# A change to a kernel

A Trainium2 kernel in raw Bass. Each change is traced through the code before it is run; then its result is given, and at the end why.

## The inputs

The reference program's inputs, by name, type and shape:

~~~text
x: float32 [4, 512, 512]
ctx_1024: float32 [4, 512, 256]
mask_BxS2_bf1: bool [4, 512]
L0_xattn_Wq: float32 [128, 256]
L0_xattn_bq: float32 [128]
L0_xattn_Wk: float32 [128, 256]
L0_xattn_bk: float32 [128]
L0_ffn_gate_w: float32 [8, 512]
L0_ffn_expert_fc1: float32 [8, 352, 512]
L0_ffn_expert_fc2: float32 [8, 352, 512]
L0_ffn_expert_proj: float32 [8, 512, 352]
L0_ffn_shared_fc1: float32 [1408, 512]
L0_ffn_shared_fc2: float32 [1408, 512]
L0_ffn_shared_proj: float32 [512, 1408]
L0_ffn_shared_gate_w: float32 [1, 512]
L1_xattn_Wq: float32 [512, 2048]
L1_xattn_Wk: float32 [256, 1024]
L1_xattn_Wv: float32 [256, 1024]
L1_xattn_Wo: float32 [2048, 512]
L1_ffn_SU_ug: float32 [512]
L1_ffn_SU_dp: float32 [2048]
L1_ffn_Wscale_ug: float32 [4096]
L1_ffn_Wscale_dp: float32 [512]
L1_ffn_W_up: float32 [2048, 512]
L1_ffn_W_gate: float32 [2048, 512]
L1_ffn_W_down: float32 [512, 2048]
~~~

## The kernel

This version passes the check below. Parts that the changes do not touch are left out, as marked.

~~~python
import math
from contextlib import ExitStack
import numpy as np
import concourse.bass as bass
from concourse import mybir
F32 = mybir.dt.float32
F32R = mybir.dt.float32r
U8 = mybir.dt.uint8
I32 = mybir.dt.int32
ALU = mybir.AluOpType
ACT = mybir.ActivationFunctionType
AX = mybir.AxisListType
P = 128
B, S, C = 4, 512, 512
# ... lines 15 to 42 left out
    def __init__(self, eng, sem, n=0):
        self.eng, self.sem, self.n = eng, sem, n
# ... lines 45 to 75 left out
def ln_buffers(sb, sem, xn, R=None, xT=None):
# ... lines 77 to 84 left out
def ln_gpsimd(pool, R, shift=None):
# ... lines 86 to 88 left out
    def rstd(b):
        t = slice(TT * b, TT * b + TT)
        pool.wait_ge(R.stats_done, TT * (b + 1))
        ch.link(pool.tensor_scalar(R.veps[:, t], R.mv[:, t, 1], EPS, None, ALU.add))
# ... lines 93 to 145 left out
        sb, _, sem = scope(nc, top, "moe")
# ... lines 147 to 194 left out
    def sem(n):
        return ctx.enter_context(nc.semaphore(f"{name}_{n}"))
    return sb, ps, sem
def shared_buffers(nc, ctx, G):
    sb, _, sem = scope(nc, ctx, "moe")
# ... lines 200 to 211 left out
def split_shared_hi(act, G, j, raw, hi, loads):
    act.wait_ge(G.raw_loaded[j], 16 * loads)
    for part in range(3):
        c = slice(part * C, (part + 1) * C)
        act.activation(hi[:, c], raw[:, c], ACT.Copy).then_inc(G.w_hi, 1)
def split_shared_lo(eng, G, at, raw, hi, lo):
    for part in range(3):
        c = slice(part * C, (part + 1) * C)
        eng.wait_ge(G.w_hi, at * 3 + part + 1)
        eng.wait_ge(G.w_ready, at * 3 + part)
# ... lines 222 to 228 left out
def channel_attention(nc, io, G):
# ... lines 230 to 240 left out
    with ExitStack() as ctx:
        sb, ps, sem = scope(nc, ctx, "ca")
# ... lines 243 to 282 left out
        M = Bag()
        M.wk_loaded = sem("wk_loaded")
        M.zeros_ready = sem("zeros_ready")
        M.wk_hi = sem("wk_hi")
        M.wk_ready = sem("wk_ready")
        M.key_done = sem("key_done")
        M.key_out = sem("key_out")
        M.ident_loaded = sem("ident_loaded")
        M.small_loaded = sem("small_loaded")
        M.const_loaded = sem("const_loaded")
        M.w_hi = sem("w_hi")
        M.w_ready = sem("w_ready")
        M.ctx_hi = sem("ctx_hi")
        M.ctx_ready = sem("ctx_ready")
        M.had_ready = sem("had_ready")
        M.qk_done = sem("qk_done")
        M.qk_hi = sem("qk_hi")
        M.qk_ready = sem("qk_ready")
        M.s_done = sem("s_done")
        M.max_ready = sem("max_ready")
        M.exp_done = sem("exp_done")
        M.norm_ready = sem("norm_ready")
        M.a_turned = sem("a_turned")
        M.a_hi = sem("a_hi")
        M.a_ready = sem("a_ready")
        M.x_done = sem("x_done")
        M.x_added = sem("x_added")
        M.chain = sem("chain")
        M.wd_scaled = sem("wd_scaled")
        M.wd_hi = sem("wd_hi")
        M.wd_ready = sem("wd_ready")
        M.wd_done = sem("wd_done")
        M.wd_out = sem("wd_out")
# ... lines 316 to 329 left out
        with nc.Block() as block:
# ... lines 331 to 507 left out
            def _(dve):
# ... lines 509 to 511 left out
                def qk_low(b, js=(0, 1)):
                    for j in js:
                        dve.wait_ge(M.qk_hi, 2 * b + j + 1)
                        dve.scalar_tensor_tensor(out=qkl[b % 2][:, j, :], in0=psQ[j][:], scalar=bias[:, j:j + 1],
                                                 in1=f32(qkh[b % 2][:, j, :]), op0=ALU.add,
# ... lines 517 to 536 left out
                def add_x(t):
                    dve.wait_ge(M.x_done, t + 1)
                    dve.tensor_tensor(x[:, t, :], sum_bank(t)[:], x[:, t, :], ALU.add).then_inc(M.x_added, 1)
# ... lines 540 to 692 left out
def shared_expert(nc, io, G):
    NG, GC, LAST = 3, GROUP, 3
    XN = 2 * SUBS
    STEPS = B * GC
    COUNT_STEP, MARK_STEPS, FILL_STEPS = 7, (1, 4), (3, 6)
    LINKS = 2
    with ExitStack() as ctx:
        sb, ps, sem = scope(nc, ctx, "moe")
# ... lines 701 to 708 left out
        hhi = [sb(f"hidden_hi{i}", [P, S], F32R) for i in range(2)]
# ... lines 710 to 717 left out
        M = Bag()
        M.w_hi, M.w_ready, raw_loaded, xn_stored = G.w_hi, G.w_ready, G.raw_loaded, G.xn_stored
        M.fold_loaded = sem("fold_loaded")
        M.fold_stored = sem("fold_stored")
        M.gate_done = sem("gate_done")
        M.up_done = sem("up_done")
        M.silu_done = sem("silu_done")
        M.hidden_steps = sem("hidden_steps")
        M.hidden_ready = sem("hidden_ready")
        M.hidden_free = sem("hidden_free")
        M.y_added = sem("y_added")
        M.const_loaded = sem("const_loaded")
        M.stored = sem("stored")
        M.prep = sem("prep")
        M.prep_pool = sem("prep_pool")
        M.prep_pe = sem("prep_pe")
        M.prep_act = sem("prep_act")
# ... lines 735 to 779 left out
        M.routed = sem("routed")
        M.counted = sem("counted")
        M.route_chain = sem("route_chain")
        M.counts_ready = sem("counts_ready")
        M.hot_ready = sem("hot_ready")
        M.table_summed = sem("table_summed")
        M.table_taken = sem("table_taken")
# ... lines 787 to 818 left out
        with nc.Block() as block:
# ... lines 820 to 839 left out
            def _(pool):
# ... lines 841 to 847 left out
                for k in range(C // FOLD):
# ... lines 849 to 853 left out
                    for st in range(4):
                        src = fold[st % 2][:].rearrange("p (a two b) c -> p a two (b c)", two=2, b=1 << st)
                        dst = fold[1 - st % 2][:].rearrange("p (a two b) c -> p a two (b c)", two=2, b=1 << st)
                        pool.tensor_tensor(dst[:, :, 0, :], src[:, :, 0, :], src[:, :, 1, :], ALU.add).then_inc(M.prep_pool, 1)
# ... lines 858 to 867 left out
            def _(act):
# ... lines 869 to 889 left out
                def body(g, gc, which):
                    for s in range(B * gc):
# ... lines 892 to 899 left out
                        act.wait_ge(M.hidden_ready, g * STEPS + s + 1)
# ... lines 901 to 923 left out
            def _(dve):
                def split_lo(g, j):
                    for part in range(3):
                        c = slice(part * C, (part + 1) * C)
                        dve.wait_ge(M.w_hi, (g * GC + j) * 3 + part + 1)
# ... lines 929 to 931 left out
                dve.tensor_tensor(x[:, NT - 1, :], G.last_sum[:], x[:, NT - 1, :], ALU.add).then_inc(M.y_added, 1)
                dve.sem_inc(M.hidden_ready, 2)
# ... lines 934 to 936 left out
                def rank_experts(q):
# ... lines 938 to 948 left out
                    rt.link(dve.tensor_tensor(beats[:], beats[:], ties[:], ALU.add))
                    rt.link(dve.reduce_sum(rank[:, t, :], beats[:], axis=AX.X))
                def choose():
# ... lines 952 to 955 left out
                    dve.tensor_tensor(chosen[:], first[0][:], first[1][:], ALU.add).then_inc(M.routed, 1)
# ... lines 957 to 962 left out
                def place_tiles():
# ... lines 964 to 966 left out
                    rt.link(dve.tensor_scalar(load[:], load[:], float(P - 1), None, ALU.add))
# ... lines 968 to 973 left out
                    rt.link(dve.scalar_tensor_tensor(out=odd[:], in0=big, scalar=-float(SUBS), in1=small,
                                                     op0=ALU.mult, op1=ALU.add))
                    rt.link(dve.reduce_sum(odds, odd[:], axis=AX.X))
                    rt.link(dve.tensor_scalar(odds, odds, SMALLS + 0.5, None, ALU.is_gt))
                    rt.link(dve.tensor_tensor(big[:, E - 1:E], big[:, E - 1:E], odds, ALU.add))
                    before(start[:, 0, :], big)
                    rt.link(dve.tensor_tensor(end[:, 0, :], start[:, 0, :], big, ALU.add))
# ... lines 981 to 983 left out
                    rt.link(dve.scalar_tensor_tensor(out=small, in0=whole[:], scalar=-float(SUBS), in1=small,
                                                     op0=ALU.mult, op1=ALU.add))
                    rt.link(dve.tensor_scalar(small, small, 0.0, None, ALU.max))
                    before(start[:, 1, :], small)
                    rt.link(dve.tensor_scalar(start[:, 1, :], start[:, 1, :], float(BIGS), None, ALU.add))
                    rt.link(dve.tensor_tensor(end[:, 1, :], start[:, 1, :], small, ALU.add))
                def place_slots():
# ... lines 991 to 999 left out
                    rt.link(dve.tensor_scalar(start[:, 1, :], start[:, 1, :], float(P), float(BIGS * (SLOTS - P)), ALU.mult, ALU.add))
                    rt.link(dve.tensor_tensor(start[:, 1, :], start[:, 1, :], whole[:], ALU.subtract))
                    rt.link(dve.tensor_tensor(start[:, 1, :], start[:, 1, :], start[:, 0, :], ALU.subtract))
                    rt.link(dve.tensor_tensor(slot[:], slot[:], start[:, 0, :].unsqueeze(1).broadcast_to([P, NT, E]), ALU.add))
                    rt.link(dve.tensor_tensor(later[:], later[:], start[:, 1, :].unsqueeze(1).broadcast_to([P, NT, E]), ALU.mult))
                    rt.link(dve.tensor_tensor(slot[:], slot[:], later[:], ALU.add))
# ... lines 1006 to 1024 left out
                def mark_rows(k):
                    for part, t in zip(at_low, (slice(0, HEAD), slice(HEAD, NT))):
                        n = t.stop - t.start
                        rt.link(dve.tensor_tensor(part, low_f[:, t].unsqueeze(2).broadcast_to([P, n, P]),
                                                  upto.unsqueeze(1).broadcast_to([P, n, P]), ALU.is_equal))
                    dve.sem_inc(M.hot_ready, 1)
                def take_table(k):
# ... lines 1032 to 1035 left out
                    else:
                        dve.wait_ge(M.table_taken, 1)
                        dve.tensor_tensor(G.slot_token[:], bank[:, 0:TABLE], table[:], ALU.add).then_inc(M.table_taken, 1)
# ... lines 1039 to 1068 left out
                ch.link(dve.tensor_tensor(fold2[:], ident[0:2 * RG, 0:RG], ident[0:2 * RG, RG:2 * RG], ALU.add))
# ... lines 1070 to 1082 left out
                def body(g, gc, which):
                    def add_x(b):
                        dve.wait_ge(M.hidden_free, g * STEPS + (b + 1) * gc + 2)
                        for lt in range(TT):
# ... lines 1087 to 1089 left out
                            ins = dve.scalar_tensor_tensor(out=x[:, t, :], in0=psY[lt][:], scalar=sig[:, t:t + 1],
                                                           in1=x[:, t, :], op0=ALU.mult, op1=ALU.add)
                            ins.then_inc(M.y_added, 1)
                    for s in range(B * gc):
# ... lines 1094 to 1103 left out
                        dve.tensor_copy(hhi[s % 2][:], hid[:]).then_inc(M.hidden_steps, 1)
                        dve.wait_ge(M.hidden_steps, n + LINKS)
                        dve.tensor_tensor(hlo[s % 2][:], hid[:], f32(hhi[s % 2][:]), ALU.subtract).then_inc(M.hidden_ready, 1)
# ... lines 1107 to 1139 left out
            def _(pe):
# ... lines 1141 to 1188 left out
                def down_step(g, gc, s, which):
                    b, j = divmod(s, gc)
                    at = g * STEPS + s
                    pe.wait_ge(M.hidden_ready, at + 3)
                    if j == 0:
                        pe.wait_ge(M.y_added, (g * B + b) * TT + 1)
                    for lt in range(TT):
                        m = slice(lt * P, (lt + 1) * P)
                        last = product(pe, psY[lt][:], (hhi[s % 2][:, m], hlo[s % 2][:, m]),
# ... lines 1198 to 1275 left out
def sparse_experts(nc, io, G):
    GATE, UP, DOWN = 0, KC * F_MOE, 2 * KC * F_MOE
    widths = [min(P, F_MOE - f * P) for f in range(FCH)]
    with ExitStack() as ctx:
        sb, ps, sem = scope(nc, ctx, "ex")
# ... lines 1281 to 1289 left out
        hh = sb("hidden_hi", [P, FCH, SLOTS], F32R)
# ... lines 1291 to 1297 left out
        M = Bag()
        gu_loaded, down_loaded, rows_loaded = G.gate_up_loaded, G.down_loaded, G.rows_loaded
        y_stored = G.y_stored
        M.mask_loaded = sem("mask_loaded")
        M.second_gate_loaded = sem("second_gate_loaded")
        M.tail_added = sem("tail_added")
        M.gu_hi = sem("gate_up_hi")
        M.gu_ready = sem("gate_up_ready")
        M.down_hi = sem("down_hi")
        M.down_ready = sem("down_ready")
        M.turned = sem("turned")
        M.x_hi = sem("x_hi")
        M.x_ready = sem("x_ready")
        M.h_done = sem("h_done")
        M.silu_done = sem("silu_done")
        M.prod_done = sem("prod_done")
        M.hT_done = sem("hidden_turned")
        M.hidden_hi = sem("hidden_hi")
        M.hidden_ready = sem("hidden_ready")
        M.y_done = sem("y_done")
        M.y_copied = sem("y_copied")
# ... lines 1319 to 1343 left out
        with nc.Block() as block:
# ... lines 1345 to 1378 left out
            def _(act):
# ... lines 1380 to 1399 left out
                def hidden_high(t):
                    act.wait_ge(M.hT_done, t.smalls + 1)
                    if t.j != LAST.j:
                        act.wait_ge(M.y_done, t.subs_before)
                    act.activation(small_hidden(t)[0], psX[:, 0:FCH * P].rearrange("p (f n) -> p f n", f=FCH),
                                   ACT.Copy).then_inc(M.hidden_hi, 1)
# ... lines 1406 to 1410 left out
                def body(t, which):
# ... lines 1412 to 1417 left out
                    if t.small:
                        act.wait_ge(M.h_done, t.h_before + 1)
                        act.wait_ge(M.prod_done, t.steps_before)
                        act.activation(silu[:, 0:F_MOE], psH[0][:, 0:F_MOE], ACT.Silu).then_inc(M.silu_done, 1)
                    else:
                        for f, w in enumerate(widths):
                            act.wait_ge(M.h_done, t.h_before + f + 1)
                            if which != "first":
                                act.wait_ge(M.prod_done, t.steps_before)
# ... lines 1427 to 1438 left out
                    if t.small:
                        hidden_high(t)
# ... lines 1441 to 1450 left out
            def _(dve):
# ... lines 1452 to 1464 left out
                def hidden_low(t):
                    dve.wait_ge(M.hidden_hi, t.steps_before + 1)
                    hi, lo = small_hidden(t)
                    dve.tensor_tensor(lo, psX[:, 0:FCH * P].rearrange("p (f n) -> p f n", f=FCH),
                                      f32(hi), ALU.subtract).then_inc(M.hidden_ready, 1)
                dve.sem_inc(M.gu_ready, 2)
                dve.sem_inc(M.x_ready, SUBS)
                for lt in range(TT):
                    t = NT - TT + lt
                    dve.scalar_tensor_tensor(out=G.x[:, t, :], in0=G.last_y[lt][:], scalar=G.sig[:, t:t + 1],
                                             in1=G.x[:, t, :], op0=ALU.mult, op1=ALU.add).then_inc(M.tail_added, 1)
                turned_low(FIRST_TILE.after(1))
                split_down(FIRST_TILE)
                def body(t, which):
# ... lines 1479 to 1482 left out
                    if t.small:
                        dve.wait_ge(M.silu_done, t.steps_before + 1)
                        dve.wait_ge(M.h_done, t.h_before + 2)
                        dve.wait_ge(M.hidden_ready, t.steps_before)
                        dve.tensor_tensor(prod[:, 0:F_MOE], psH[1][:, 0:F_MOE], silu[:, 0:F_MOE], ALU.mult).then_inc(M.prod_done, 1)
                    else:
                        for f, w in enumerate(widths):
                            dve.wait_ge(M.silu_done, t.steps_before + f + 1)
                            if which != "first":
                                dve.wait_ge(M.hidden_ready, t.steps_before)
                            dve.tensor_tensor(chunk(prod, f), psH[f][0:w, SLOTS:], chunk(silu, f), ALU.mult).then_inc(M.prod_done, 1)
# ... lines 1494 to 1500 left out
                    if t.j == LAST.j - 1:
                        dve.tensor_scalar(G.mask_bias[:], mask8[:], MASKED, -MASKED, ALU.mult, ALU.add)
                    if t.small:
                        hidden_low(t)
                    else:
                        for f, w in enumerate(widths):
                            dve.wait_ge(M.prod_done, t.steps_before + f + 1)
                            if which != "first":
                                dve.wait_ge(M.y_done, t.subs_before)
                            dve.tensor_copy(hh[0:w, f, :], chunk(prod, f)).then_inc(M.hidden_hi, 1)
                            dve.wait_ge(M.hidden_hi, t.steps_before + f + 1)
                            dve.tensor_tensor(hl[0:w, f, :], chunk(prod, f), f32(hh[0:w, f, :]), ALU.subtract).then_inc(M.hidden_ready, 1)
# ... lines 1513 to 1518 left out
            def _(pe):
# ... lines 1520 to 1526 left out
                def turn_hidden(t):
                    pe.wait_ge(M.prod_done, t.steps_before + 1)
                    pe.wait_ge(M.hidden_ready, t.steps_before)
# ... lines 1530 to 1532 left out
                def down(t, subs=None):
                    pe.wait_ge(M.hidden_ready, t.steps_before + t.steps)
# ... lines 1535 to 1544 left out
                def gate_up(t, which):
# ... lines 1546 to 1558 left out
                    for f, w in enumerate(widths):
                        if which == "first" and f == FCH - 1:
                            pe.wait_ge(M.tail_added, TT)
                        if second(t):
                            pe.wait_ge(M.prod_done, f + 1)
# ... lines 1564 to 1571 left out
                def body(t, which):
                    pe.wait_ge(M.gu_ready, t.n * 2 + 2)
                    pe.wait_ge(M.x_ready, t.subs_before + t.subs)
                    if which != "first" and not second(t):
                        pe.wait_ge(M.prod_done, t.steps_before)
# ... lines 1577 to 1618 left out
def cross_attention(nc, io, G, L):
# ... lines 1620 to 1624 left out
    with ExitStack() as ctx:
        sb, ps, sem = scope(nc, ctx, "xa")
# ... lines 1627 to 1665 left out
        M = Bag()
        kv_loaded = [sem(f"kv_loaded{i}") for i in range(2)]
        kv_stored = [sem(f"kv_stored{i}") for i in range(STAGES)]
        M.y_taken = sem("y_taken")
        M.y_chain = sem("y_chain")
        M.o_loaded = sem("o_loaded")
        M.wkv_ready = sem("wkv_ready")
        M.kv_done = sem("kv_done")
        M.kv_out = sem("kv_out")
        M.kv_hi = sem("kv_hi")
        M.kv_ready = sem("kv_ready")
        M.q_hi = sem("q_hi")
        M.q_ready = sem("q_ready")
        M.wo_hi = sem("wo_hi")
        M.wo_ready = sem("wo_ready")
        M.proj_done = sem("proj_done")
        M.proj_hi = sem("proj_hi")
        M.proj_ready = sem("proj_ready")
        M.s_done = sem("s_done")
        M.max_ready = sem("max_ready")
        M.exp_done = sem("exp_done")
        M.inv_ready = sem("inv_ready")
        M.norm_even = sem("norm_even")
        M.norm_odd = sem("norm_odd")
        M.p_turned = sem("p_turned")
        M.pt_hi = sem("pt_hi")
        M.pt_ready = sem("pt_ready")
        M.o_done = sem("o_done")
        M.x_added = sem("x_added")
        M.chain = sem("chain")
# ... lines 1696 to 1748 left out
        with nc.Block() as block:
# ... lines 1750 to 1989 left out
            def _(dve):
# ... lines 1991 to 2001 left out
                def masked_max(i, slot, b):
# ... lines 2003 to 2005 left out
                    dve.tensor_tensor_reduce(out=prob[slot][:], in0=psS[slot % 2][:], in1=maskb[:, b * S:(b + 1) * S],
                                             scale=-SCALE, scalar=3.4e38, op0=ALU.add, op1=ALU.min,
# ... lines 2008 to 2020 left out
                def add_x(pair, b, tt):
                    dve.wait_ge(M.o_done, pair * TT + tt + 1)
                    t = TT * b + tt
                    dve.tensor_tensor(x[:, t, :], psO[tt % 2][:], x[:, t, :], ALU.add).then_inc(M.x_added, 1)
                yc = Chain(dve, M.y_chain)
                def add_experts(t):
                    dve.wait_ge(y_loaded[t % RING], 32 * (t // RING + 1))
                    for k in range(2):
                        yc.link(dve.scalar_tensor_tensor(out=x[:, t, :], in0=y_rows[t % RING][k], scalar=G.weight[k][:, t:t + 1],
                                                         in1=x[:, t, :], op0=ALU.mult, op1=ALU.add))
# ... lines 2031 to 2320 left out
KEPT = 7
PAIR_BATCHES = ((0, 1), (2, 3))
FLUSH = ((10, NF - 1), (5, 10, NF - 1))
class Step:
    def __init__(self, kind, pair, j, batch):
        self.kind, self.pair, self.j, self.batch = kind, pair, j, batch
        self.tail = []
        self.pairs = self.event = 0
# ... lines 2329 to 2331 left out
def final_steps():
    steps = []
    for p, (a, b) in enumerate(PAIR_BATCHES):
        plain = 0 if p else PLAIN
        steps += [Step("plain", p, j, a) for j in range(plain)]
        kept = []
        for j in range(plain, NF):
            kept.append(len(steps))
            steps.append(Step("pair", p, j, a))
            if j in FLUSH[p] and not (plain and j == NF - 1):
                steps[-1].tail, kept = kept, []
        steps += [Step("plain", p, j, b) for j in range(plain)]
        if kept:
            steps[-1].tail = kept
    return steps
def final_events(steps):
    events = []
    for s, st in enumerate(steps):
        st.pairs = sum(r.kind == "pair" for r in steps[:s])
        st.event = len(events)
        events.append(Event(st.batch, st.j))
        for r in st.tail:
# ... lines 2354 to 2362 left out
STEPS = final_steps()
EVENTS = final_events(STEPS)
NSTEPS, NEVENTS = len(STEPS), len(EVENTS)
LAST_PLAIN = max(s for s, st in enumerate(STEPS) if st.kind == "plain")
TAILS = [r for st in STEPS for r in st.tail]
def is_pair(s):
    return s < NSTEPS and STEPS[s].kind == "pair"
def splits_before(s):
    return s + (STEPS[s].pairs if s < NSTEPS else len(TAILS))
# ... lines 2372 to 2374 left out
    sb, _, sem = scope(nc, ctx, "late")
# ... lines 2376 to 2426 left out
def row_fly(pool, L, t):
# ... lines 2428 to 2431 left out
    def butterfly(dst, src, view):
        src, dst = (v.rearrange(view, two=2, n=P) for v in (src, dst))
        pool.tensor_tensor(dst[:, :, 0, :], src[:, :, 0, :], src[:, :, 1, :], ALU.add).then_inc(L.flown, 1)
# ... lines 2435 to 2499 left out
def final_ffn(nc, io, G, L):
    with ExitStack() as ctx:
        sb, ps, sem = scope(nc, ctx, "ffn")
# ... lines 2503 to 2507 left out
        part = [sb(f"part{i}", [P, S], F32)[:] for i in range(2)]
        hhi = [sb(f"hidden_hi{i}", [P, S], F32R) for i in range(2)]
        hlo = [sb(f"hidden_lo{i}", [P, S], F32R) for i in range(2)]
        kept = [G.rows[:, i * S:(i + 1) * S] for i in range(KEPT - KEPT // 2)]
        kept += [G.wv_room[:, i * S:(i + 1) * S] for i in range(KEPT // 2)]
        part.append(G.wv_room[:, KEPT // 2 * S:(KEPT // 2 + 1) * S])
# ... lines 2514 to 2518 left out
        bank_p1 = bank_p7 = psU[1]
        bank_p2 = bank_p3 = psG[0]
        bank_p6 = bank_p4 = psU[0]
        bank_p5 = psG[1]
        X = Operands(L)
        up_s, gate_s = L.scales[:, 0, :], L.scales[:, 1, :]
        M = Bag()
        M.dn_hi = sem("down_hi")
        M.dn_ready = sem("down_ready")
        M.sums_taken = sem("sums_taken")
        M.sums_chain = sem("sums_chain")
        M.gate_done = sem("gate_done")
        M.step_done = sem("step_done")
        M.silu_done = sem("silu_done")
        M.prod_done = sem("prod_done")
        M.hidden_hi = sem("hidden_hi")
# ... lines 2535 to 2541 stand in the diff
        M.down_done = sem("down_done")
        M.y_done = sem("y_done")
        M.y_added = sem("y_added")
        M.stored = sem("stored")
        M.scaled = sem("scaled")
        M.x_hi = sem("x_hi")
        M.x_lo = sem("x_lo")
        M.t_odd = sem("t1_t2")
        M.t_even = sem("t3_t4")
        TURNS = {0: (4,), 1: (5,), 2: (6, 7), 15: (8, 9), 16: (10,), 17: (11,), 18: (12, 13), 19: (14,), 20: (15,)}
        ROTATES = {1: 2, 2: 3, 17: 4, 18: 5, 19: 6, 20: 7}
        NORMS = {1: (6,), 2: (7,), 9: (8,), 10: (9,), 16: (10, 11), 17: (12,), 18: (13,), 19: (14, 15)}
        STATS = {6: 2, 8: 3}
        X_ORDER = ("b1", "b2", "t1", "t2", "t3", "t4"), ("a1", "a2", "b2", "t1", "t2", "t3", "t4")
        SOURCE = {"a1": (X.a[0], X.raw_a[0]), "a2": (X.a[1], X.raw_a[1]), "b1": (X.b[0], X.raw_b[0]), "b2": (X.b[1], X.raw_b[1]),
                  "t1": (X.t1, X.raw_t1), "t2": (X.t2, X.raw_t2), "t3": (X.t3, X.raw_t3), "t4": (X.t4, X.raw_t4)}
# ... lines 2558 to 2564 stand in the diff
            return q * len(SUMS) + SUMS.index(name) + 1
        def pair_step(q):
            return [s for s in range(NSTEPS) if is_pair(s)][q]
        def bank_of(s, i):
            return (psG, psU)[i][s % 2]
        with nc.Block() as block:
            @block.sync
            def _(sp):
                load_down(sp, G, L, 1)
                load_gate_up(sp, io, G, L, 2)
                load_down(sp, G, L, 2)
                def store(d):
                    b, g = EVENTS[d].batch, EVENTS[d].group
                    for lt in range(TT):
# ... lines 2579 to 2584 left out
                for s, st in enumerate(STEPS):
                    if s + 3 < NSTEPS:
                        sp.wait_ge(L.gu_ready, splits_before(s + 1))
                        load_gate_up(sp, io, G, L, s + 3)
                    for d in range(st.event, st.event + 1 + len(st.tail)):
                        next_down(d)
                    if s == LAST_PLAIN + 3:
                        store(STEPS[LAST_PLAIN - PLAIN].event)
                        store(STEPS[LAST_PLAIN].event)
                store(STEPS[-1].event)
# ... lines 2595 to 2597 left out
            def _(pool):
                rstd = ln_gpsimd(pool, L.R, L.shift)
                sums = Chain(pool, M.sums_chain)
                def weight_sums(s):
                    pool.wait_ge(L.gu_ready, splits_before(s) + 1)
                    q = [final_raw(G, s)[0][:, i * 2 * P:(i + 1) * 2 * P] for i in range(4)]
                    sums.link(pool.tensor_tensor(q[3], q[2], q[3], ALU.add))
                    sums.link(pool.tensor_tensor(q[2], q[0], q[2], ALU.subtract))
                    sums.link(pool.tensor_tensor(q[0], q[3], q[0], ALU.subtract))
                    pool.tensor_tensor(q[1], q[1], q[0], ALU.subtract).then_inc(M.sums_taken, 1)
                def t3(p):
                    pool.wait_ge(M.t_odd, 2 * p + 1)
                    if p == 0:
                        pool.wait_ge(M.x_lo, x_count(p, "b1"))
                    pool.tensor_tensor(X.raw_t3, X.raw_b[1], X.raw_b[0], ALU.subtract).then_inc(M.t_even, 1)
# ... lines 2613 to 2621 stand in the diff
                    if s in STATS:
                        rstd(STATS[s])
                    for t in NORMS.get(s, ()):
                        row_fly(pool, L, t)
            @block.scalar
            def _(act):
                def split_down(d):
                    if d < NEVENTS:
                        act.wait_ge(L.dn_loaded[d % 3], 16 * (d // 3 + 1))
                        if d >= 3:
                            act.wait_ge(M.down_done, d - 2)
                        act.activation(dn_hi[d % 3][:], final_raw(G, d)[1], ACT.Copy).then_inc(M.dn_hi, 1)
                def split_gate_up(s):
                    if 2 <= s < NSTEPS:
                        act.wait_ge(M.step_done, s - 1)
                        split_gate_up_hi(act, G, L, s)
                def split_sums(s):
                    if is_pair(s):
                        act.wait_ge(M.sums_taken, STEPS[s].pairs + 1)
# ... lines 2641 to 2655 left out
                def tail_high(s, e):
                    if e < len(STEPS[s].tail):
                        r = STEPS[s].tail[e]
                        n = STEPS[r].pairs
                        act.wait_ge(M.kept_ready, n + 1)
                        if n >= 2:
                            act.wait_ge(M.down_done, STEPS[TAILS[n - 2]].read + 1)
                        act.activation(thi[n % 2], kept[n % KEPT], ACT.Copy).then_inc(M.tail_hi, 1)
                def beside(s):
                    for i, t in enumerate(TURNS.get(s, ())):
                        u_high(act, L, t, bank_of(s, i))
                    if s in ROTATES:
                        for half in range(2):
                            rot_copy(act, L, ROTATES[s], half, bank_of(s, half))
# ... lines 2670 to 2675 stand in the diff
                        act.wait_ge(M.hidden_ready, s if is_pair(s - 1) else s - 1)
                    if q:
                        act.wait_ge(M.kept_ready, q)
                    act.wait_ge(M.gate_done, s - q + 1)
                    silu(s, s % 2, psG[s % 2][:] if s else L.first_gate[:])
                split_down(0)
                act.wait_ge(M.scaled, 3)
# ... lines 2683 to 2689 stand in the diff
                            split_down(st.event)
                        if s == PLAIN - 1:
                            split_sums(s + 1)
                        beside(s - 1)
                        if s == PLAIN - 2:
                            x_high(0, "b1")
                            x_high(0, "b2")
                            x_high(0, "t1")
                        if s == PLAIN - 1:
                            x_high(0, "t2")
                        if s == LAST_PLAIN - 1:
                            x_high(1, "a1")
                            x_high(1, "a2")
                        if s == LAST_PLAIN:
                            split_sums(s + 1)
                    else:
# ... lines 2706 to 2716 stand in the diff
                            x_high(st.pair, "t4")
                        if tail:
                            tail_high(s - 1, 0)
# ... lines 2720 to 2725 stand in the diff
                    for t in NORMS.get(s, ()):
                        row_norm(act, G, L, t)
                    if s == LAST_PLAIN:
                        split_down(st.event + 1)
                        tail_high(s, 0)
                        beside(s)
                        for e in range(len(st.tail)):
                            split_down(st.event + 2 + e)
# ... lines 2734 to 2739 stand in the diff
                    split_down(STEPS[-1].event + 2 + e)
            @block.vector
            def _(dve):
                def split_down(d):
                    if d < NEVENTS:
                        dve.wait_ge(M.dn_hi, d + 1)
                        dve.tensor_tensor(dn_lo[d % 3][:], final_raw(G, d)[1], f32(dn_hi[d % 3][:]),
                                          ALU.subtract).then_inc(M.dn_ready, 1)
                def split_gate_up(s):
                    if 2 <= s < NSTEPS:
                        split_gate_up_lo(dve, G, L, s)
                def split_sums(s):
                    if is_pair(s):
# ... lines 2753 to 2769 left out
                def tail_low(s, e):
                    if e < len(STEPS[s].tail):
                        n = STEPS[STEPS[s].tail[e]].pairs
                        dve.wait_ge(M.tail_hi, n + 1)
                        dve.tensor_tensor(tlo[n % 2], kept[n % KEPT], f32(thi[n % 2]), ALU.subtract).then_inc(M.tail_ready, 1)
                def add_y(d):
                    ev = EVENTS[d]
                    if ev.stop:
                        for lt in range(TT):
                            t = TT * ev.batch + lt
                            if lt < TT - 1:
                                dve.wait_ge(M.y_done, (TT - 1) * ev.group + lt + 1)
                            else:
                                dve.wait_ge(M.down_done, d + 1)
                            dve.tensor_tensor(x[:, t, :], psY[lt][:], x[:, t, :], ALU.add).then_inc(M.y_added, 1)
                def beside(s):
                    for i, t in enumerate(TURNS.get(s, ())):
                        u_low(dve, L, t, bank_of(s, i))
                def hidden(s, n, up):
                    j, q = STEPS[s].j, STEPS[s].pairs
                    if is_pair(s):
                        dve.wait_ge(M.added, added_count(q, "up_a"))
                    else:
                        dve.wait_ge(M.step_done, s + 1)
# ... lines 2794 to 2837 stand in the diff
                    t = NT - TT + tt
                    dve.tensor_tensor(x[:, t, :], L.last_sums[tt % 2][:], x[:, t, :], ALU.add)
                ch = Chain(dve, M.scaled)
                ch.link(dve.tensor_tensor(up_s, L.tabs[:, 0, :], L.tabs[:, 2, :], ALU.mult))
                dve.tensor_scalar(gate_s, L.tabs[:, 1, :], float(C ** -0.5), None, ALU.mult).then_inc(M.scaled, 1)
                ch.n += 1
                ch.link(dve.tensor_scalar(up_s, up_s, float((C * INTER) ** -0.5), None, ALU.mult))
                split_down(0)
                for s, st in enumerate(STEPS):
                    q, opens = st.pairs, is_pair(s) and not is_pair(s - 1)
                    tail = STEPS[s - 1].tail if s and not opens else []
                    if st.kind == "plain":
                        split_gate_up(s + 1)
                        if s:
                            split_down(st.event)
# ... lines 2853 to 2856 left out
                        if s:
                            add_y(STEPS[s - 1].event)
# ... lines 2859 to 2871 left out
                    else:
                        if opens:
                            x_low(st.pair, "t3")
                        split_gate_up(s + 1)
                        gate_a(q)
                        sixth(q)
                        if not (opens and STEPS[s - 1].tail):
                            split_down(STEPS[s - 1].event + 1)
                        seventh(q)
                        if opens:
                            x_low(st.pair, "t4")
                        if tail:
                            tail_low(s - 1, 0)
                            add_y(STEPS[s - 1].event)
                        else:
                            split_sums(s + 1)
                            if opens:
                                add_y(STEPS[s].event - 1)
# ... lines 2890 to 2896 stand in the diff
                            if e == 0:
                                split_sums(s + 1)
                        if tail:
                            add_y(st.event - 1)
                    if s in STATS:
                        for t in range(STATS[s] * TT, STATS[s] * TT + TT):
                            stats(t)
                    if s == LAST_PLAIN:
                        split_down(st.event + 1)
                        tail_low(s, 0)
                        beside(s)
                        t1(1)
                        for e in range(len(st.tail)):
                            split_down(st.event + 2 + e)
# ... lines 2911 to 2915 left out
                add_y(STEPS[-1].event)
                split_down(STEPS[-1].event + 1)
                for e in range(len(STEPS[-1].tail)):
                    tail_low(NSTEPS - 1, e)
                    split_down(STEPS[-1].event + 2 + e)
                add_y(NEVENTS - 1)
            @block.tensor
            def _(pe):
# ... lines 2924 to 2928 left out
                def gate_up(s):
# ... lines 2930 to 2935 left out
                    if s >= 2:
                        pe.wait_ge(M.prod_done, s - 1)
                        beside_taken(s - 2)
                    x_of = X.b if st.batch else X.a
                    for i, done in ((0, M.gate_done), (1, M.step_done))[s == 0:]:
                        if s and is_pair(s - 1):
                            pe.wait_ge(M.added, added_count(st.pairs - 1, ("gate_b", "up_a")[i]))
# ... lines 2943 to 2948 left out
                def times(bank, w, quarter, xs):
                    for m in range(2):
                        c = slice((2 * quarter + m) * P, (2 * quarter + m + 1) * P)
                        last = product(pe, bank[:], (w[0][:, c], w[1][:, c]), (xs[0][:, m, :], xs[1][:, m, :]),
                                       m == 0, m == 1)
                    return last
                def pair_up(s, between):
                    st = STEPS[s]
                    q, p = st.pairs, st.pair
                    w, sums = (L.gu_hi[s % 2], L.gu_lo[s % 2]), (sum_hi[s % 2], sum_lo[s % 2])
                    opens = not is_pair(s - 1)
                    pe.wait_ge(L.gu_ready, splits_before(s) + 2)
                    if opens:
# ... lines 2962 to 2968 stand in the diff
                        pe.wait_ge(M.silu_done, s + q)
                    else:
                        pe.wait_ge(M.added, added_count(q - 1, "gate_b"))
                    times(bank_p2, w, 1, X.a[1]).then_inc(M.product_done, 1)
                    if opens:
                        pe.wait_ge(M.prod_done, s)
                        pe.wait_ge(M.x_lo, x_count(p, "t2"))
                    else:
                        pe.wait_ge(M.added, added_count(q - 1, "up_a"))
                    times(bank_p6, sums, 0, X.t2).then_inc(M.product_done, 1)
                    between(range(TT // 2))
                    if opens:
                        pe.wait_ge(M.x_lo, x_count(p, "t3"))
                    pe.wait_ge(M.p1_copied, q + 1)
                    times(bank_p7, sums, 2, X.t3).then_inc(M.product_done, 1)
                    between(range(TT // 2, TT))
                    pe.wait_ge(M.added, added_count(q, "gate_a"))
                    times(bank_p3, sums, 1, X.b[1]).then_inc(M.product_done, 1)
                    if opens:
                        pe.wait_ge(M.x_lo, x_count(p, "t4"))
                    pe.wait_ge(M.added, added_count(q, "p1_p6"))
                    times(bank_p4, w, 3, X.t4).then_inc(M.step_done, 1)
                def down(d, hi, lo, tiles):
                    ev = EVENTS[d]
                    pe.wait_ge(M.dn_ready, d + 1)
                    for lt in tiles:
# ... lines 2995 to 3001 left out
                        if lt == TT - 1:
                            last.then_inc(M.down_done, 1)
                def down_step(s, tiles=range(TT)):
                    pe.wait_ge(M.hidden_ready, s + 1)
                    down(STEPS[s].event, hhi[s % 2], hlo[s % 2], tiles)
                def down_kept(r, tiles=range(TT)):
                    n = STEPS[r].pairs
                    pe.wait_ge(M.tail_ready, n + 1)
                    down(STEPS[r].read, thi[n % 2], tlo[n % 2], tiles)
                def turns(s):
                    if s in TURNS:
                        pe.wait_ge(M.prod_done, s + 1)
                        for i, t in enumerate(TURNS[s]):
                            turn_row(pe, L, ident, t, bank_of(s, i))
                def rotates(s):
                    if s in ROTATES:
                        if s in TURNS:
                            pe.wait_ge(L.u_ready, TURNS[s][-1] + 1)
                        pe.wait_ge(M.prod_done, s + 1)
# ... lines 3021 to 3024 left out
                for s, st in enumerate(STEPS):
                    if s == LAST_PLAIN:
# ... lines 3027 to 3029 left out
                        for r in st.tail[:-1]:
                            down_kept(r)
                        pair_up(s + 1, lambda tiles: down_kept(st.tail[-1], tiles))
                    elif is_pair(s + 1):
                        pair_up(s + 1, lambda tiles: down_step(s, tiles))
                        for r in st.tail:
                            down_kept(r)
                    else:
                        if s + 1 < NSTEPS:
# ... lines 3039 to 3042 left out
                        for r in st.tail:
# ... lines 3044 to 3097 left out
~~~

## The check

Each version is built for the chip and then run in the instruction-level simulator with its race detector on. The run must end, and the outputs must be finite and agree with the reference within bounds. A version can fail by a data race, a semaphore race, a deadlock, NaN or inf, wrong values, a read of memory that it has not written, or a refusal by the build. The simulator fills memory that was never written with NaN and refuses most reads of bytes that still belong to an earlier tile.

## Change 1, to the kernel above

~~~diff
--- before.py
+++ after.py
@@ -2535,7 +2535,9 @@
         M.hidden_ready = sem("hidden_ready")
         M.product_done = sem("product_done")
         M.p1_copied = sem("p1_copied")
+        M.p5_copied = sem("p5_copied")
         M.added = sem("products_added")
+        M.p5_added = sem("p5_added")
         M.kept_ready = sem("kept_ready")
         M.tail_hi = sem("tail_hi")
         M.tail_ready = sem("tail_ready")
@@ -2558,7 +2560,7 @@
         def x_count(p, name):
             return p * len(X_ORDER[0]) + X_ORDER[p].index(name) + 1
         PRODUCTS = "p5", "p1", "p2", "p6", "p7", "p3"
-        SUMS = "gate_a", "p1_p6", "p1_p6_p5", "p1_p6_p7", "up_b", "gate_b", "up_a"
+        SUMS = "gate_a", "p1_p6", "p1_p6_p7", "gate_b", "up_a"
         def product_count(q, name):
             return q * len(PRODUCTS) + PRODUCTS.index(name) + 1
         def added_count(q, name):
@@ -2613,9 +2615,19 @@
                 def t4(p):
                     pool.wait_ge(M.t_odd, 2 * p + 2)
                     pool.tensor_tensor(X.raw_t4, X.raw_a[1], X.raw_t2, ALU.subtract).then_inc(M.t_even, 1)
+                def add_p5(q):
+                    pool.wait_ge(M.p5_copied, q + 1)
+                    pool.wait_ge(M.added, added_count(q, "p1_p6"))
+                    if q:
+                        pool.wait_ge(M.kept_ready, q)
+                    pool.tensor_tensor(part[2], part[0], kept[q % KEPT], ALU.add).then_inc(M.p5_added, 1)
+                    pool.wait_ge(M.added, added_count(q, "p1_p6_p7"))
+                    pool.tensor_tensor(kept[q % KEPT], part[0], kept[q % KEPT], ALU.add).then_inc(M.p5_added, 1)
                 for s in range(NSTEPS):
                     if is_pair(s + 1):
                         weight_sums(s + 1)
+                    if is_pair(s):
+                        add_p5(STEPS[s].pairs)
                     if s in (PLAIN - 1, LAST_PLAIN):
                         t3(STEPS[s + 1].pair)
                         t4(STEPS[s + 1].pair)
@@ -2670,6 +2682,10 @@
                 def silu(s, n, src):
                     j = STEPS[s].j
                     act.activation(part[n], src, ACT.Silu, scale=gate_s[:, j:j + 1]).then_inc(M.silu_done, 1)
+                def hidden_high(s):
+                    act.wait_ge(M.prod_done, s + 1)
+                    act.wait_ge(M.down_done, STEPS[s - 2].event + 1)
+                    act.activation(hhi[s % 2][:], part[1], ACT.Copy).then_inc(M.hidden_hi, 1)
                 def plain_silu(s):
                     q = STEPS[s].pairs
                     if s >= 2:
@@ -2683,7 +2699,10 @@
                 for s, st in enumerate(STEPS):
                     q, opens = st.pairs, is_pair(s) and not is_pair(s - 1)
                     tail = STEPS[s - 1].tail if s and not opens else []
+                    followed = s > 1 and is_pair(s - 1) and STEPS[s - 2].tail
                     if st.kind == "plain":
+                        if s and is_pair(s - 1) and not followed:
+                            hidden_high(s - 1)
                         split_gate_up(s + 1)
                         plain_silu(s)
                         if s:
@@ -2706,11 +2725,18 @@
                         if opens:
                             x_high(st.pair, "t3")
                         split_gate_up(s + 1)
+                        if q >= KEPT:
+                            act.wait_ge(M.tail_ready, q - KEPT + 1)
+                        act.wait_ge(M.product_done, product_count(q, "p5"))
+                        act.activation(kept[q % KEPT], bank_p5[:], ACT.Copy).then_inc(M.p5_copied, 1)
+                        if not (opens or followed):
+                            hidden_high(s - 1)
+                        act.wait_ge(M.product_done, product_count(q, "p1"))
+                        if opens:
+                            act.wait_ge(M.hidden_ready, s)
+                        act.activation(part[0], bank_p1[:], ACT.Copy).then_inc(M.p1_copied, 1)
                         if not (opens and STEPS[s - 1].tail):
                             split_down(STEPS[s - 1].event + 1)
-                        act.wait_ge(M.hidden_ready, s)
-                        act.wait_ge(M.product_done, product_count(q, "p1"))
-                        act.activation(part[0], bank_p1[:], ACT.Copy).then_inc(M.p1_copied, 1)
                         act.wait_ge(M.added, added_count(q, "gate_a"))
                         silu(s, 1, part[1])
                         if opens:
@@ -2720,6 +2746,8 @@
                         split_sums(s + 1)
                         act.wait_ge(M.added, added_count(q, "gate_b"))
                         silu(s, 2, part[2])
+                        if tail:
+                            hidden_high(s)
                         for e in range(len(tail)):
                             split_down(STEPS[s - 1].event + 2 + e)
                             tail_high(s - 1, e + 1)
@@ -2734,6 +2762,7 @@
                             tail_high(s, e + 1)
                             if e < 3:
                                 x_high(1, ("b2", "t1", "t2")[e])
+                hidden_high(NSTEPS - 1)
                 split_down(STEPS[-1].event + 1)
                 for e in range(len(STEPS[-1].tail)):
                     tail_high(NSTEPS - 1, e)
@@ -2794,44 +2823,42 @@
                     dve.wait_ge(M.silu_done, s + q + 1)
                     dve.scalar_tensor_tensor(out=part[n], in0=up, scalar=up_s[:, j:j + 1],
                                              in1=part[n], op0=ALU.mult, op1=ALU.mult).then_inc(M.prod_done, 1)
-                    dve.wait_ge(M.prod_done, s + 1)
-                    if s >= 2:
-                        dve.wait_ge(M.down_done, STEPS[s - 2].event + 1)
-                    dve.tensor_copy(hhi[s % 2][:], part[n]).then_inc(M.hidden_hi, 1)
+                    if is_pair(s):
+                        keep(s)
+                    else:
+                        dve.wait_ge(M.prod_done, s + 1)
+                        if s >= 2:
+                            dve.wait_ge(M.down_done, STEPS[s - 2].event + 1)
+                        dve.tensor_copy(hhi[s % 2][:], part[n]).then_inc(M.hidden_hi, 1)
                     dve.wait_ge(M.hidden_hi, s + 1)
                     dve.tensor_tensor(hlo[s % 2][:], part[n], f32(hhi[s % 2][:]), ALU.subtract).then_inc(M.hidden_ready, 1)
                 def keep(s):
                     j, q = STEPS[s].j, STEPS[s].pairs
                     dve.wait_ge(M.silu_done, s + q + 2)
+                    dve.wait_ge(M.p5_added, 2 * q + 2)
                     tile = kept[q % KEPT]
                     dve.scalar_tensor_tensor(out=tile, in0=tile, scalar=up_s[:, j:j + 1], in1=part[2],
                                              op0=ALU.mult, op1=ALU.mult).then_inc(M.kept_ready, 1)
                 def gate_a(q):
                     dve.wait_ge(M.product_done, product_count(q, "p2"))
                     dve.wait_ge(M.p1_copied, q + 1)
+                    dve.wait_ge(M.hidden_ready, pair_step(q))
                     dve.tensor_tensor(part[1], bank_p2[:], part[0], ALU.add).then_inc(M.added, 1)
                 def sixth(q):
                     dve.wait_ge(M.product_done, product_count(q, "p6"))
                     dve.wait_ge(M.added, added_count(q, "gate_a"))
                     dve.tensor_tensor(part[0], bank_p6[:], part[0], ALU.add).then_inc(M.added, 1)
-                    if q:
-                        dve.wait_ge(M.kept_ready, q)
-                    dve.wait_ge(M.added, added_count(q, "p1_p6"))
-                    dve.tensor_tensor(part[2], bank_p5[:], part[0], ALU.add).then_inc(M.added, 1)
                 def seventh(q):
                     dve.wait_ge(M.product_done, product_count(q, "p7"))
-                    dve.wait_ge(M.added, added_count(q, "p1_p6_p5"))
+                    dve.wait_ge(M.p5_added, 2 * q + 1)
                     dve.tensor_tensor(part[0], bank_p7[:], part[0], ALU.add).then_inc(M.added, 1)
-                    if q >= KEPT:
-                        dve.wait_ge(M.tail_ready, q - KEPT + 1)
-                    dve.wait_ge(M.added, added_count(q, "p1_p6_p7"))
-                    dve.tensor_tensor(kept[q % KEPT], bank_p5[:], part[0], ALU.add).then_inc(M.added, 1)
                 def gate_b(q):
                     dve.wait_ge(M.product_done, product_count(q, "p3"))
+                    dve.wait_ge(M.p5_added, 2 * q + 1)
                     dve.tensor_tensor(part[2], bank_p3[:], part[2], ALU.add).then_inc(M.added, 1)
                 def up_a(q):
                     dve.wait_ge(M.step_done, pair_step(q) + 1)
-                    dve.wait_ge(M.added, added_count(q, "up_b"))
+                    dve.wait_ge(M.p5_added, 2 * q + 2)
                     dve.tensor_tensor(part[0], bank_p4[:], part[0], ALU.add).then_inc(M.added, 1)
                 stats, _, _ = ln_vector(dve, L.R, x, None, None)
                 for tt in range(TT - len(L.last_sums), TT):
@@ -2890,7 +2917,6 @@
                         gate_b(q)
                         up_a(q)
                         hidden(s, 1, part[0])
-                        keep(s)
                         for e in range(len(tail)):
                             split_down(STEPS[s - 1].event + 2 + e)
                             tail_low(s - 1, e + 1)
@@ -2962,7 +2988,8 @@
                         pe.wait_ge(M.prod_done, s - 1)
                         pe.wait_ge(M.x_lo, x_count(p, "t1"))
                     else:
-                        pe.wait_ge(M.added, added_count(q - 1, "up_b"))
+                        pe.wait_ge(M.p5_copied, q)
+                        pe.wait_ge(M.added, added_count(q - 1, "p1_p6_p7"))
                     times(bank_p5, sums, 3, X.t1).then_inc(M.product_done, 1)
                     times(bank_p1, w, 0, X.a[0]).then_inc(M.product_done, 1)
                     if opens:
~~~

### Trace

1. Hunks in order.
- Semaphores `p5_copied` and `p5_added` are added.
- `SUMS` shrinks from seven names to five, so `added` counts 5 per pair.
- Pool gains `add_p5(q)`, which reads `part[0]` and `kept[q % KEPT]` and writes `part[2]` and `kept`.
- ACT gains `hidden_high(s)`, which writes `hhi[s % 2]` from `part[1]`.
- The ACT loop gains `followed`. It calls `hidden_high(s - 1)` in a plain step after a pair, and in a pair step that neither opens nor is followed.
- The ACT pair branch copies `bank_p5` (psG[1]) into `kept`; the p1 copy moves earlier and its `hidden_ready` wait now applies to openers only.
- ACT calls `hidden_high(s)` in a pair step with `tail`, and once at the end.
- DVE `hidden` calls `keep(s)` for pairs instead of copying to `hhi`; `sixth`, `seventh`, `gate_b` and `up_a` change their waits, and two DVE sums vanish.
- The standalone `keep(s)` goes.
- PE's p5 wait becomes `p5_copied` q plus `p1_p6_p7`.

2. Count of `added`. DVE order per pair is gate_a, sixth (p1_p6), seventh (p1_p6_p7), gate_b, up_a: five increments in the order of the new `SUMS`. At q=0 they give 1..5, at q=1 they give 6..10. The numbers match.

3. Is `kept[q % KEPT]` safe for the ACT copy? At q=7, slot 0 was last read by `tail_low` of pair 0. The copy waits `act.wait_ge(M.tail_ready, q - KEPT + 1)`, which is 1, and `tail_ready` follows `tail_hi`, so both readers are done. Pool waits `p5_copied` q+1 before reading. The first Pool add bumps `p5_added` to 2q+1, and the second waits `p1_p6_p7`, which DVE raises only after `p5_added` 2q+1. Its in-place write of `kept` is thus ordered after the earlier read. `keep` waits 2q+2.

4. `part[2]`: Pool's write at q waits `kept_ready` q, so the previous `keep` has finished reading it. `gate_b` waits 2q+1, and `silu(s, 2, part[2])` waits `gate_b`. Operands of Pool are all SBUF; ACT alone reads the PSUM bank, and the Trainium skill bars GpSimd and DMA (on the PSUM page). So the access is legal.

5. `part[0]`: `seventh` overwrites it after `p5_added` 2q+1, hence after Pool's first read. `up_a` overwrites it after 2q+2. Does ACT's next p1 copy race with DVE's product reading `part[0]`? In an ordinary pair step, `hidden_high(s - 1)` precedes the copy and waits `prod_done` s. In a followed step that call was issued a step earlier. Openers wait `hidden_ready` s. `part[1]` is covered by the new `dve.wait_ge(M.hidden_ready, pair_step(q))` in `gate_a`.

6. Banks: PE writes p5 into psG[1] only after `p5_copied` q, and p1 into psU[1] after `p1_p6_p7` of q-1, which has read p7 from there. Those lines replace the old `up_b` wait adequately.

7. Which pair steps get a `hidden_high`? DVE `hidden(s)` for a pair waits `dve.wait_ge(M.hidden_hi, s + 1)`, and DVE no longer increments `hidden_hi` for pairs. Exactly one ACT call per pair step is therefore required. Step layout from `final_steps`: PLAIN plain steps, pairs j=PLAIN..NF-1 (tail at j=10), then PLAIN plain steps of batch b, the last of which takes `steps[-1].tail = kept`. Then come batch 2 pairs j=0.. with tails at 5, 10, NF-1.

8. First opener, s=PLAIN. Its own visit has `tail=[]`. At s=PLAIN+1, `followed` looks at `STEPS[PLAIN - 1].tail`, which is empty, so `hidden_high(PLAIN)` is issued. Middle pair, and the pair with j=10: issued at the next step likewise. The pair with j=11 sees `tail` from j=10, issues its own call, and the next step skips it because `followed` is true. These trips give one each.

9. Second opener: let L = LAST_PLAIN. Is `STEPS[L].tail` non-empty? `if j in FLUSH[p] and not (plain and j == NF - 1)` keeps the last batch-0 group unflushed, so the pairs after j=10 are handed to step L. PE's use of `st.tail[-1]` at `s == LAST_PLAIN` agrees. At s=L+1 the step opens, so `tail = STEPS[s - 1].tail if s and not opens else []` yields `[]`; `if tail: hidden_high(s)` does not run, and `not (opens or followed)` is false. So the call must come at s=L+2.

10. At s=L+2: `followed = s > 1 and is_pair(s - 1) and STEPS[s - 2].tail`. `is_pair(L+1)` is true and `STEPS[L].tail` is non-empty, so `followed` is truthy. `if not (opens or followed): hidden_high(s - 1)` is skipped. `followed` assumes step L+1 handled that tail, but an opener does not. At L+2 `tail` is `STEPS[L+1].tail`, empty because the first flush of batch 2 is at j=5. So `hidden_high(L + 1)` is issued nowhere.

11. Could another increment satisfy the wait? Before it, steps 0..L supply L+1 increments; DVE at L+1 needs `hidden_hi` >= L+2. The next ACT call is `hidden_high(L + 2)`, at s=L+3, and it waits `prod_done` L+3. DVE raises that only in `hidden(L + 2)`, behind the blocked wait. DVE stops in `hidden(L + 1)`, so `hidden_ready` stays at L+1. ACT then stalls as well, and PE stalls in `down_step(L + 1)`, which waits L+2. The printed ACT lines of that branch contain no other `hidden_hi` increment.

12. Does the earlier part hang? In an ordinary pair step ACT's `hidden_high(s - 1)` sits behind the p5 copy of s, which needs PE's p5 of s, which needs the sums split of s. DVE issues `split_sums(s + 1)` before `hidden` when there is no tail. With a tail it comes after, which is why ACT calls `hidden_high(s)` early there. Pool's `weight_sums(s + 1)` needs only weight splits issued before these points. No earlier cycle appears.

13. Weighing: buffer and bank ordering closes everywhere traced. The missing `hidden_high` for the pair that opens the second batch pair is certain on every schedule. DVE should wait for ever on `hidden_hi` at that step, with ACT and PE following. The forecast is a deadlock.

Verdict before the run: it deadlocks (chance of passing: 4 in 100).

### Result

The version failed with a data race.

~~~text
RaceCondition: Single-core race (core 0)
WRITE(ffn_part0) without proper synchronization with prior op WRITE(ffn_part0) which is DVE instruction #2881, but this WRITE is only synchronized with DVE instructions through #2880.
Prior Instruction I-16740 : DVE TensorTensor wait:S[ffn_p5_added]>=24 out=[dt.float32@ffn_part0_set:[[512, 128], [1, 512]]] in=[dt.float32@ffn_ps_up0_set:[[512, 128], [1, 512]], dt.float32@ffn_part0_set:[[512, 128], [1, 512]]] op=AluOpType.add  update:S[ffn_products_added]++1
Current Instruction I-15715 : ACT Activation wait:S[ffn_product_done]>=74 out=[dt.float32@ffn_part0_set:[[512, 128], [1, 512]]] in=[dt.float32@ffn_ps_up1_set:[[512, 128], [1, 512]], 0, 1, 0] func=ActivationFunctionType.Copy  update:S[ffn_p1_copied]++1
~~~

## Trying a fix

Step 10 found it. `ffn_product_done` 74 = 12*6+2 is ACT's q=12 `p1` copy; `ffn_p5_added` 24 = 2*11+2 is DVE's q=11 `up_a`. The skipped `hidden_high(L + 1)` also removed the `prod_done` wait between these writes. `followed` must require that the flushing step was a pair.

~~~diff
--- before.py
+++ after.py
@@ -2700,5 +2700,5 @@
                     q, opens = st.pairs, is_pair(s) and not is_pair(s - 1)
                     tail = STEPS[s - 1].tail if s and not opens else []
-                    followed = s > 1 and is_pair(s - 1) and STEPS[s - 2].tail
+                    followed = s > 1 and is_pair(s - 1) and is_pair(s - 2) and STEPS[s - 2].tail
                     if st.kind == "plain":
                         if s and is_pair(s - 1) and not followed:
~~~

`followed` now holds exactly when the previous visit issued its own `hidden_high(s)`, so every pair gets one call. At L+2 the call waits `prod_done` L+2 before the copy into `part[0]`, and it feeds DVE's `hidden_hi` wait. PE's p5 of L+2 needs no `hidden_ready` of L+1, so no cycle appears. The remaining risk is a fault in the second batch of pairs, which the first run never reached; its ordering closes on paper. Chance of passing: 86 in 100.

The patched version passed the check.

The pass confirms that `is_pair(s - 2)` clears the race and that the run ends; the patched version was not run on a chip. It cures the fault, adds no order beyond the missing call, and gives up nothing of the change. That q = 11 is step L+1 rests on `PLAIN` and `NF`, which are not printed. "which the first run never reached" is false on that same reading: the message's two writes belong to that batch's first two pairs.

## Why change 1 failed

A write must be ordered, directly or through a chain of waits, after the earlier accesses to the same bytes on other engines. Before the change, `act.wait_ge(M.hidden_ready, s)` stood before the p1 copy in every pair step; the change kept it for openers only. At L+2, ACT's printed waits before the p1 copy, and PE's before it issues p1, stop short of `up_a` of L+1. By the code a chip would have both the unordered writes and the hang at L+1 (not run).

The trace in hindsight. Step 5 went wrong: "In a followed step that call was issued a step earlier." It was assumed, not checked, that every followed step has a predecessor that took the tail. Steps 9 and 10 then showed that L+2 does not, but step 5 was not reopened, so the missing call was treated only as a missing `hidden_hi` increment and not as a missing `prod_done` wait. Step 13's "buffer and bank ordering closes everywhere traced" is false for the same reason: `part[0]` is left open at L+2.

The printed order would have shown which comes first. PE issues p5 and p1 of L+2 before `between`, so before it blocks in `down_step(L + 1)`. DVE takes its part of the sums split before `hidden`, since the opener takes the `else` branch. ACT can therefore reach the p1 copy, and the detector objects before the engines stop.

Steps 7 to 11 found the missing call correctly. The deadlock they named has the same origin and is absent from the patched version.

To carry over. When a call that both increments and waits is moved under conditions, count its issues per step at each boundary between step kinds, and where one is missing follow the lost wait as well as the lost increment: an unordered write reached before the engines stall is reported ahead of the hang.
